# Layer 1 start-up: the three-way split of the node table moved into the first bucket group, with the matching buffer, load and wait order

A Trainium2 kernel in raw Bass, reviewed for correctness before it was run.

## The reference

~~~python
import numpy as np
import jax
import jax.numpy as jnp
def _softmax(x, axis=-1):
    return jax.nn.softmax(x, axis=axis)
def _gelu(x):
    return jax.nn.gelu(x, approximate=True)
def _silu(x):
    return jax.nn.silu(x)
def _sigmoid(x):
    return jax.nn.sigmoid(x)
def _layernorm(x, axis=-1, eps=1e-05):
    m = jnp.mean(x, axis=axis, keepdims=True)
    v = jnp.var(x, axis=axis, keepdims=True)
    return (x - m) / jnp.sqrt(v + eps)
def _scatter_add(tgt, idx, src, axis=0):
    return tgt.at[idx].add(src)
def _segment_sum(src, seg, n):
    return jax.ops.segment_sum(src, seg, n)
kernel_name = 'mk_gnn_preln_d2_gnn_r8_d22651'
def setup_inputs(seed: int=0):
    np.random.seed(seed)
    _w = jnp.asarray
    def _rec_inputs():
        import jax
        import jax.numpy as jnp
        _gk = jax.random.key(seed)
        x = -0.0005121 + 1.001 * jax.random.normal(jax.random.fold_in(_gk, 1), (6250, 64), jnp.float32)
        _s = jax.random.randint(jax.random.fold_in(_gk, 2), (100000,), 0, 6250, jnp.int32)
        _d = jax.random.randint(jax.random.fold_in(_gk, 3), (100000,), 0, 6250, jnp.int32)
        _loop = jnp.arange(6250, dtype=jnp.int32)
        src = jnp.concatenate([_s, _d, _loop])
        dst = jnp.concatenate([_d, _s, _loop])
        _o = jnp.argsort(dst, stable=True)
        src = src[_o]
        dst = dst[_o]
        edge_attr_16 = 0.000312547 + 1.00004 * jax.random.normal(jax.random.fold_in(_gk, 11), (206250, 16), jnp.float32)
        edge_attr_64 = -6.74381e-05 + 0.999835 * jax.random.normal(jax.random.fold_in(_gk, 12), (206250, 64), jnp.float32)
        return (x, src, dst, edge_attr_16, edge_attr_64)
    x, src, dst, edge_attr_16, edge_attr_64 = _rec_inputs()
    def _L0_gnn_setup():
        import jax, jax.numpy as jnp
        import numpy as np
        N_NODES = 6250
        N_EDGES = 125000
        IN_SIZE = 64
        OUT_SIZE = 64
        EDGE_DIM = 16
        BN_EPS = 1e-05
        GIN_EPS = 0.0
        key = jax.random.key(seed)
        ks = jax.random.split(key, 10)
        s = 1.0 / np.sqrt(IN_SIZE)
        return {'x': jax.random.normal(ks[0], (N_NODES, IN_SIZE), dtype=jnp.float32), 'edge_index': jax.random.randint(ks[1], (2, N_EDGES), 0, N_NODES, dtype=jnp.int64), 'edge_attr': jax.random.normal(ks[2], (N_EDGES, EDGE_DIM), dtype=jnp.float32), 'W_edge': jax.random.uniform(ks[3], (IN_SIZE, EDGE_DIM), jnp.float32, -s, s), 'b_edge': jnp.zeros((IN_SIZE,), jnp.float32), 'W1': jax.random.uniform(ks[4], (OUT_SIZE, IN_SIZE), jnp.float32, -s, s), 'b1': jnp.zeros((OUT_SIZE,), jnp.float32), 'gamma': jnp.ones((OUT_SIZE,), jnp.float32), 'beta': jnp.zeros((OUT_SIZE,), jnp.float32), 'W2': jax.random.uniform(ks[5], (OUT_SIZE, OUT_SIZE), jnp.float32, -1.0 / np.sqrt(OUT_SIZE), 1.0 / np.sqrt(OUT_SIZE)), 'b2': jnp.zeros((OUT_SIZE,), jnp.float32)}
    _L0_gnn_all = _L0_gnn_setup()
    _L0_gnn_in = {k: v for k, v in _L0_gnn_all.items() if k in ('W_edge', 'b_edge', 'W1', 'b1', 'gamma', 'beta', 'W2', 'b2')}
    del _L0_gnn_all
    def _L1_gnn_setup():
        import jax, jax.numpy as jnp
        import numpy as np
        N_NODES = 6250
        N_EDGES = 156250
        D_NODE = 64
        D_EDGE = 64
        M_OUT = 64
        U_OUT = 64
        key = jax.random.key(seed)
        k1, k2, k3, k4, k5, k6 = jax.random.split(key, 6)
        H = jax.random.normal(k1, (N_NODES, D_NODE), dtype=jnp.float32)
        Xe = jax.random.normal(k2, (N_EDGES, D_EDGE), dtype=jnp.float32)
        id_Xe = jax.random.randint(k3, (2, N_EDGES), 0, N_NODES, dtype=jnp.int64)
        M_W = jax.random.normal(k4, (M_OUT, D_NODE + D_EDGE), dtype=jnp.float32) * 0.05
        M_b = jnp.zeros((M_OUT,), dtype=jnp.float32)
        U_W = jax.random.normal(k5, (U_OUT, D_NODE + M_OUT), dtype=jnp.float32) * 0.05
        U_b = jnp.zeros((U_OUT,), dtype=jnp.float32)
        return {'H': H, 'Xe': Xe, 'id_Xe': id_Xe, 'M_W': M_W, 'M_b': M_b, 'U_W': U_W, 'U_b': U_b}
    _L1_gnn_all = _L1_gnn_setup()
    _L1_gnn_in = {k: v for k, v in _L1_gnn_all.items() if k in ('M_W', 'M_b', 'U_W', 'U_b')}
    del _L1_gnn_all
    return {'x': x, 'src': src, 'dst': dst, 'edge_attr_16': edge_attr_16, 'edge_attr_64': edge_attr_64, 'L0_gnn_W_edge': _L0_gnn_in['W_edge'], 'L0_gnn_b_edge': _L0_gnn_in['b_edge'], 'L0_gnn_W1': _L0_gnn_in['W1'], 'L0_gnn_b1': _L0_gnn_in['b1'], 'L0_gnn_gamma': _L0_gnn_in['gamma'], 'L0_gnn_beta': _L0_gnn_in['beta'], 'L0_gnn_W2': _L0_gnn_in['W2'], 'L0_gnn_b2': _L0_gnn_in['b2'], 'L1_gnn_M_W': _L1_gnn_in['M_W'], 'L1_gnn_M_b': _L1_gnn_in['M_b'], 'L1_gnn_U_W': _L1_gnn_in['U_W'], 'L1_gnn_U_b': _L1_gnn_in['U_b']}
def reference(x, src, dst, edge_attr_16, edge_attr_64, L0_gnn_W_edge, L0_gnn_b_edge, L0_gnn_W1, L0_gnn_b1, L0_gnn_gamma, L0_gnn_beta, L0_gnn_W2, L0_gnn_b2, L1_gnn_M_W, L1_gnn_M_b, L1_gnn_U_W, L1_gnn_U_b):
    import jax
    import jax.numpy as jnp
    def _L0_gnn_ref(x, edge_index, edge_attr, W_edge, b_edge, W1, b1, gamma, beta, W2, b2):
        import jax, jax.numpy as jnp
        import numpy as np
        N_NODES = 6250
        N_EDGES = 125000
        IN_SIZE = 64
        OUT_SIZE = 64
        EDGE_DIM = 16
        BN_EPS = 1e-05
        GIN_EPS = 0.0
        src = edge_index[0]
        dst = edge_index[1]
        ea = edge_attr @ W_edge.T + b_edge
        msg = jax.nn.relu(x[src] + ea)
        agg = jax.ops.segment_sum(msg, dst, num_segments=x.shape[0])
        h = (1.0 + GIN_EPS) * x + agg
        h = h @ W1.T + b1
        mean = jnp.mean(h, axis=0)
        var = jnp.var(h, axis=0)
        h = gamma * (h - mean) * jax.lax.rsqrt(var + BN_EPS) + beta
        h = jax.nn.relu(h)
        return h @ W2.T + b2
    def _L1_gnn_ref(H, Xe, id_Xe, M_W, M_b, U_W, U_b):
        import jax, jax.numpy as jnp
        import numpy as np
        N_NODES = 6250
        N_EDGES = 156250
        D_NODE = 64
        D_EDGE = 64
        M_OUT = 64
        U_OUT = 64
        features = H[id_Xe[0]]
        M_in = jnp.concatenate([features, Xe], axis=1)
        Y = jax.nn.relu(M_in @ M_W.T + M_b)
        Z = jax.ops.segment_sum(Y, id_Xe[1], num_segments=H.shape[0])
        U_in = jnp.concatenate([H, Z], axis=1)
        H_next = jax.nn.relu(U_in @ U_W.T + U_b)
        return H_next
    edge_index = jnp.stack([src, dst])
    h = jnp.maximum(_layernorm(x, axis=-1), 0.0)
    x = x + _L0_gnn_ref(h, edge_index, edge_attr_16, L0_gnn_W_edge, L0_gnn_b_edge, L0_gnn_W1, L0_gnn_b1, L0_gnn_gamma, L0_gnn_beta, L0_gnn_W2, L0_gnn_b2)
    h = jnp.maximum(_layernorm(x, axis=-1), 0.0)
    x = x + _L1_gnn_ref(h, edge_attr_64, edge_index, L1_gnn_M_W, L1_gnn_M_b, L1_gnn_U_W, L1_gnn_U_b)
    return x
_drawn_inputs = setup_inputs
def setup_inputs(seed=0):
    import zlib
    import numpy as np
    out = dict(_drawn_inputs(seed))
    spreads = {'L0_gnn_b_edge': (0.0, 0.417),
     'L0_gnn_b1': (0.0, 0.8),
     'L0_gnn_gamma': (1.0, 0.2),
     'L0_gnn_beta': (0.0, 0.329),
     'L0_gnn_b2': (0.0, 0.1),
     'L1_gnn_M_b': (0.0, 0.1),
     'L1_gnn_U_b': (0.0, 0.1)}
    factors = {}
    for name, (base, spread) in spreads.items():
        noise = np.random.default_rng([zlib.crc32(name.encode()), seed]).standard_normal(out[name].shape)
        drawn = base * np.exp(spread * noise) if base else spread * noise
        out[name] = jnp.asarray(drawn.astype(out[name].dtype))
    for name, factor in factors.items():
        out[name] = (out[name] * factor).astype(out[name].dtype)
    return out
~~~

## The kernel before

This version passed the check below.

Parts that the change does not touch are left out, as marked.

~~~python
from contextlib import ExitStack
import numpy as np
import concourse.bass as bass
from concourse import mybir
F32 = mybir.dt.float32
BF16 = mybir.dt.bfloat16
I32 = mybir.dt.int32
ALU = mybir.AluOpType
ACT = mybir.ActivationFunctionType
AX_X = mybir.AxisListType.X
N = 6250
D = 64
EDGES = 206250
EDGE_DIM = (16, 64)
KD = EDGE_DIM[0] + EDGE_DIM[1]
NODE_P = 125
NODE_COLS = N // NODE_P
P = 128
BUCKET = 31
PLAIN = 16
BATCH = BUCKET + PLAIN
TILES = 1645
BATCHES = TILES // BATCH
NB = BATCHES - 1
PARTS = BATCHES
AHEAD = 3
LAST_PREPARED = NB - 1 - AHEAD
WINDOW = 128
PLAIN_WINDOW = 72
CAP = 128
GROUP_ROWS = (CAP + 1) * NODE_COLS
META = D
ROW = 2 * (D + 2)
HALF_ROW = ROW // 2
CHUNK = 4
CHUNKS = [(t, min(CHUNK, BUCKET - t)) for t in range(0, BUCKET, CHUNK)]
PLAIN_CHUNKS = [(t, min(CHUNK, PLAIN - t)) for t in range(0, PLAIN, CHUNK)]
NPC = len(PLAIN_CHUNKS)
QUARTER = 2 * CHUNK
QUARTERS = [(t, min(QUARTER, BUCKET - t)) for t in range(0, BUCKET, QUARTER)]
NQ = len(QUARTERS)
HALF = 4
HALVES = [(j, min(HALF, NODE_COLS - j)) for j in range(0, NODE_COLS, HALF)]
UNIT = 2 * HALF
UNITS = [(j, min(UNIT, NODE_COLS - j)) for j in range(0, NODE_COLS, UNIT)]
NH = len(HALVES)
NU = len(UNITS)
LOAD_UNITS = 4
LOAD_PARTS = ((0, LOAD_UNITS * UNIT), (LOAD_UNITS * UNIT, NODE_COLS - LOAD_UNITS * UNIT))
PLAIN_UNITS = [(t, min(UNIT, PLAIN - t)) for t in range(0, PLAIN, UNIT)]
NV = len(PLAIN_UNITS)
NK = NU + NV
NL = NQ + NV
FIRST_LOADS = AHEAD * NQ
LAST_TILES = -(-EDGES // P) - NB * BATCH
GENERAL = (BATCH + 1) // 2
GENERAL_HALVES = ((0, GENERAL), (GENERAL, BATCH - GENERAL))
LEVELS = (16, 8, 4, 2, 1)
RANK_COLS = NODE_COLS + len(LEVELS)
ZEROS = 264
FAR = float(CAP * NODE_COLS)
ROUND = 1.5 * (1 << 23)
PASS_WINDOW = 512
PASSES = -(-N // PASS_WINDOW)
ACC_COLS = PASSES * PASS_WINDOW
GROUP = 8
GROUPS = [(j, min(GROUP, NODE_COLS - j)) for j in range(0, NODE_COLS, GROUP)]
NG = len(GROUPS)
COL_PAIRS = NODE_COLS // 2
START_GROUP = 4
START_GROUPS = [(q, min(START_GROUP, COL_PAIRS - q)) for q in range(0, COL_PAIRS, START_GROUP)]
STAT_CHUNK = 500
STAT_CHUNKS = [(c, min(STAT_CHUNK, N - c)) for c in range(0, N, STAT_CHUNK)]
LN_EPS = 1e-5
BN_EPS = 1e-5
assert NODE_P * NODE_COLS == N and TILES * P >= EDGES and BATCHES * BATCH == TILES and 0 < LAST_TILES <= PLAIN
assert NB + PARTS <= P and ACC_COLS >= N + WINDOW and len(CHUNKS) == 8 and NB % 2 == 0
assert all(nt % 2 == 0 for j, nt in UNITS + PLAIN_UNITS)
assert NK % 2 == 1 and NL % 2 == 0 and FIRST_LOADS % 2 == 0 and NPC == 2 * NV and NV == 2 and LAST_TILES > UNIT
PARAMS = {}
PARAM_COLS = 0
for _name, _width in (("identity", P), ("iota", WINDOW), ("ones", P), ("w_edge", D), ("b_edge", D), ("b2", D), ("m_b", D), ("w1_twice", 2 * D),
                      ("w2_twice", 2 * D), ("m_node_twice", 2 * D), ("m_edge", D), ("u_node_twice", 2 * D), ("u_sum", D),
                      ("b1", 1), ("u_b", 1), ("gamma", 1), ("beta", 1), ("eps", 1)):
    PARAMS[_name] = slice(PARAM_COLS, PARAM_COLS + _width)
    PARAM_COLS += _width
class DenseSems:
    def __init__(self, sem, layer):
# ... lines 89 to 146 left out
def build(nc, x, idx, dst, attr0, attr1, params, out):
    attrs = (attr0, attr1)
    table = [nc.dram_tensor(f"node_table_l{layer}", (N, D), F32, kind="Internal").ap() for layer in range(2)]
    acc_kept = [nc.dram_tensor(f"acc_kept_l{layer}", (D, N), F32, kind="Internal").ap() for layer in range(2)]
    store = nc.dram_tensor("edge_store", (NB * GROUP_ROWS, ROW), F32, kind="Internal").ap()
    store_groups = store.rearrange("(g r) c -> g r c", r=GROUP_ROWS)
    plain_store = nc.dram_tensor("plain_store", (PARTS, P, PLAIN * D), F32, kind="Internal").ap()
    src_store = nc.dram_tensor("src_store", (NB, NODE_P, NODE_COLS * P), BF16, kind="Internal").ap()
    with ExitStack() as ctx:
        def sb(name, shape, dt=F32):
            return ctx.enter_context(nc.sbuf_tensor(name, shape, dt))
        def ps(name, shape):
            return ctx.enter_context(nc.psum_tensor(name, shape, F32))
        def sem(name):
            return ctx.enter_context(nc.semaphore(name))
# ... lines 162 to 219 left out
        side = sb("side", [P, max(attr_cols + stage_cols, 2 * nodes_cols)])
        def cols(region, at, n, rows_n=P):
            return region[0:rows_n, at:at + n]
        def by_node(v):
            return v.rearrange("p (j d) -> p j d", d=D)
        def by_pair(v):
            return v.rearrange("f (q p) -> f q p", p=NODE_P)
        xc = [by_node(cols(arena, 0, nodes_cols, NODE_P)), by_node(cols(side, 0, nodes_cols, NODE_P))]
        sq = [by_node(cols(arena, nodes_cols, nodes_cols, NODE_P)), by_node(cols(side, nodes_cols, nodes_cols, NODE_P))]
        hT = [by_pair(cols(arena, 2 * nodes_cols, turned_cols)), by_pair(cols(arena, 2 * e_cols + turned_cols, turned_cols))]
        zh = by_pair(cols(arena, 2 * e_cols, turned_cols))
        at = 2 * nodes_cols + turned_cols
        idx_all = cols(arena, at, TILES).bitcast(I32)
        dst_all = cols(arena, at + TILES, TILES).bitcast(I32)
        attr_buf = cols(side, 0, attr_cols, KD).rearrange("k (s e) -> k s e", s=2)
        stage = cols(side, attr_cols, stage_cols).rearrange("p (c t r) -> p c t r", t=CHUNK, r=ROW)
        part = gathered_rows[0:NODE_P, plain_cols:plain_cols + 2 * GROUP * D].rearrange("p (s j d) -> p s j d", s=2, d=D)
        def by_tile(v):
            return v.rearrange("p (t d) -> p t d", d=D)
        rows = [by_tile(gathered_rows[:, s * plain_cols:(s + 1) * plain_cols]) for s in range(2)]
        plain_l1 = [cols(side, i * plain_cols, plain_cols) for i in range(2)]
        plain_part = [[plain_e[:, 0, :, :]] * 2, [by_tile(v) for v in plain_l1]]
        src_l1 = [v.bitcast(BF16) for v in (ranking[0:NODE_P, 0:NODE_COLS * P // 2], cols(side, nodes_cols, NODE_COLS * P // 2, NODE_P))]
        edge = [cols(arena, s * e_cols, e_cols).rearrange("p (j r) -> p j r", r=HALF_ROW) for s in range(2)]
        at = 2 * e_cols
        dst_match = cols(arena, at, 2 * UNIT * WINDOW).rearrange("p (s t w) -> p s t w", s=2, w=WINDOW)
        at += 2 * UNIT * WINDOW
        pre = cols(arena, at, 2 * UNIT * D).rearrange("p (s t d) -> p s t d", s=2, d=D)
        at += 2 * UNIT * D
        msg = cols(arena, at, 2 * UNIT * D).rearrange("p (s t d) -> p s t d", s=2, d=D)
        at += 2 * UNIT * D
        spread_src = cols(arena, at, UNIT * P).bitcast(BF16).rearrange("p (s h e) -> p s h e", s=2, h=2)
        at += UNIT * P
        src_match = cols(arena, at, UNIT * P).bitcast(BF16).rearrange("p (s h e) -> p s h e", s=2, h=2)
        attr_g = cols(arena, 0, GENERAL * P, D)
        pre_g = cols(arena, GENERAL * P, GENERAL * D)
        msg_g = cols(arena, GENERAL * (P + D), GENERAL * D)
        dst_match_g = cols(arena, GENERAL * (P + 2 * D), PASS_WINDOW)
        window_g = cols(arena, GENERAL * (P + 2 * D) + PASS_WINDOW, PASS_WINDOW, D)
        rows_g = cols(side, 0, GENERAL * D)
        ps_b = [ps(f"ps_b{s}", [P, 512]) for s in range(2)]
        ps_r = [ps(f"ps_r{s}", [P, 512]) for s in range(2)]
# ... lines 262 to 368 left out
        def _(sp):
# ... lines 370 to 404 left out
            def load_plain_l1(m, s):
                sp.dma_start(plain_l1[s], plain_store[bass.ds(m, 1)].rearrange("a p c -> (a p) c")).then_inc(plain_l1_landed[s], 16)
            def fill(g, s):
                to = store_groups[bass.ds(g, 1), 0:CAP * NODE_COLS, :].rearrange("a (p r) c -> p (a r c)", p=P)
# ... lines 409 to 421 left out
            def store_src(g, p, u):
                j, nt = UNITS[u]
                slot = (p + u) % 2
                sp.wait_ge(src_matched, halves(g, min(2 * u + 1, NH - 1)))
                sp.sem_inc(sp_released, 1)
                sp.dma_start(src_store[bass.ds(g, 1), :, j * P:(j + nt) * P].rearrange("a p e -> (a p) e"),
                             src_match[0:NODE_P, slot, :, :].rearrange("p h e -> p (h e)")[:, 0:nt * P]).then_inc(src_stored[slot], 16)
            def load_src_part(g, p, k):
                j, nj = LOAD_PARTS[k]
                sp.dma_start(src_l1[p][:, j * P:(j + nj) * P], src_store[bass.ds(g, 1), :, j * P:(j + nj) * P]
                             .rearrange("a p e -> (a p) e")).then_inc(src_landed[p][k], 16)
            def store_nodes(layer):
                rows_of = table[layer].rearrange("(p j) d -> p j d", j=NODE_COLS)
                for g, (j, m) in enumerate(GROUPS):
                    sp.wait_ge(rows_ready[layer], g + 1)
                    sp.dma_start(rows_of[:, j:j + m, :], sq[layer][:, j:j + m, :]).then_inc(table_stored[layer], 16)
            def keep_acc(layer):
                sp.wait_ge(lower_started[layer], len(START_GROUPS))
                sp.wait_ge(upper_started[layer], len(START_GROUPS))
                sp.dma_start(acc_kept[layer], acc[:, 0:N]).then_inc(acc_stored[layer], 16)
            def general(layer):
                e, d, first = e_general, dense_sems[layer], layer * BATCHES
                sp.wait_ge(d.accumulated, NB + PARTS + 1)
                sp.wait_ge(acc_stored[layer], 16)
                sp.dma_start(acc[:, 0:N], acc_kept[layer]).then_inc(e.acc_landed, 16)
                with sp.Fori(0, BATCHES) as b:
# ... lines 448 to 486 left out
            fill(3, 1)
            sp.wait_ge(split_done[0], NG)
            sp.wait_ge(table_stored[0], 16 * NG)
            sp.wait_ge(turned[0], NG)
            sp.wait_ge(marks_set, 2)
            group_landed(0)
# ... lines 493 to 501 left out
            def next_edges(m, s):
                group_landed(m + 2)
                sp.wait_ge(dense_sems[0].rows_used, units(m, NU - 1) + 2)
                sp.sem_inc(sp_released, 1)
                load_edges(m + 2, s)
# ... lines 507 to 532 left out
            if_general(sp, lambda: general(0))
            sp.wait_ge(dense_sems[0].rows_used, NB * NU + 2)
            for g in range(2):
                for k in range(2):
                    load_edges_part(g, g, k)
            sp.wait_ge(slots_ready, NB + 1)
            for slot in range(2):
                sp.wait_ge(src_stored[slot], NB // 2 * NU * 16)
            for k in range(2):
                load_src_part(0, 0, k)
            sp.wait_ge(dense_sems[0].plain_used, plain_units(PARTS - 1, NV - 1))
            for m in range(2):
                load_plain_idx(m, m)
            store_nodes(1)
            keep_acc(1)
            sp.wait_ge(plain_stored, PARTS * 16 + 16)
            sp.wait_ge(turned[1], NG)
            for m in range(2):
                load_plain_l1(m, m)
            sp.wait_ge(table_stored[1], 16 * NG)
            for k in range(2):
                load_src_part(1, 1, k)
            def next_group(m, s):
                for k, u in enumerate((LOAD_UNITS - 1, NU - 1)):
                    sp.wait_ge(dense_sems[1].rows_used, units(m, u) + 2)
                    sp.sem_inc(sp_released, 1)
                    load_edges_part(m + 2, s, k)
            def next_plain(m, s):
                sp.wait_ge(dense_sems[1].plain_used, plain_units(m, NV - 1))
                sp.sem_inc(sp_released, 1)
                load_plain_l1(m + 2, s)
# ... lines 564 to 569 left out
            next_group(0, 0)
            with sp.Fori(0, (NB - 4) // 2) as n:
                for s in range(2):
                    turn_l1(n, s)
# ... lines 574 to 581 left out
        def _(pool):
            pool.memset(zeros[:, :], 0.0).then_inc(memsets_done, 1)
            pool.memset(w_both[:, :], 0.0).then_inc(memsets_done, 1)
            pool.memset(stage[:, :, :, 2 * D + 2:ROW], 0.0).then_inc(memsets_done, 1)
            pool.memset(acc[:, N:ACC_COLS], 0.0).then_inc(memsets_done, 1)
            pool.wait_ge(memsets_done, 4)
            def scatter(m, s, c):
                t, nt = CHUNKS[c]
# ... lines 590 to 594 left out
            def fill_buckets(m, s, turn):
                pool.wait_ge(slots_ready, m + 2)
                pool.wait_ge(filled[s], turn * 16 + 16)
                for c in range(len(CHUNKS)):
                    pool.wait_ge(evacuated_n, evacuated(m, c))
                    pool.sem_inc(pool_released, 1)
                    scatter(m, s, c)
            def gather_plain(layer, n, s):
                m = n * 2 + s
                pool.wait_ge(plain_idx_landed[s], idx_count(layer, n, s))
                for v, nt in enumerate(plain_tiles(m)):
                    pool.wait_ge(dense_sems[layer].plain_used, m * NV + (v + 1))
                    pool.sem_inc(pool_released, 1)
                    for i in range(v * UNIT, v * UNIT + nt):
# ... lines 609 to 612 left out
            for g in range(AHEAD):
                fill_buckets(g, g % 2, g // 2)
            pool.wait_ge(split_done[0], NG)
            pool.wait_ge(table_stored[0], 16 * NG)
            with pool.Fori(0, LAST_PREPARED // 2) as n:
                for s in range(2):
# ... lines 619 to 622 left out
            for m in range(LAST_PREPARED + 1, PARTS):
                gather_plain(0, m // 2, m % 2)
            def general(layer):
                e, first = e_general, layer * BATCHES
                with pool.Fori(0, BATCHES) as b:
                    for half, (at, nt) in enumerate(GENERAL_HALVES):
                        pool.wait_ge(e.batch_landed, ((b + first) * 2 + half) * 48 + 48)
                        pool.sem_inc(pool_released, 1)
                        for t in range(nt):
                            pool.indirect_dma_start(
                                out=rows_g[:, t * D:(t + 1) * D], out_offset=None, in_=table[layer],
                                in_offset=bass.IndirectOffsetOnAxis(ap=slot_idx[:, 0, t:t + 1], axis=0),
                            ).then_inc(e.rows_landed, 16)
            if_general(pool, lambda: general(0))
            pool.wait_ge(turned[0], NG)
            for g, (j, m) in enumerate(GROUPS):
                pool.wait_ge(mean_done[1], g + 1)
                pool.tensor_tensor(xc[1][:, j:j + m, :], xs[:, j:j + m, :], spread(ln_mean[:, j:j + m], m),
                                   ALU.subtract).then_inc(centred[1], 1)
            pool.wait_ge(split_done[1], NG)
            pool.wait_ge(table_stored[1], 16 * NG)
            with pool.Fori(0, NB // 2) as n:
                for s in range(2):
                    gather_plain(1, n, s)
            gather_plain(1, NB // 2, 0)
            if_general(pool, lambda: general(1))
        @block.scalar
        def _(act):
            act.sem_inc(copied, 2)
            for d in dense_sems:
                act.sem_inc(d.relu_done, 2)
# ... lines 654 to 675 left out
            def copy_turned(layer, g):
                j, m = GROUPS[g]
                act.wait_ge(turned[layer], g + 1)
                act.activation(hT[layer][:, j // 2:(j + m) // 2, :],
                               ps_b[g % 2][:, 0:512].rearrange("f (q p) -> f q p", p=P)[:, 0:m // 2, 0:NODE_P],
                               ACT.Copy).then_inc(turn_copied[layer], 1)
            def high(layer, g):
                j, m = GROUPS[g]
                act.wait_ge(rows_ready[layer], g + 1)
                act.activation(tab[:, j:j + m, 0, :], sq[layer][:, j:j + m, :], ACT.Copy).then_inc(high_done, 1)
            def middle(layer, g):
                j, m = GROUPS[g]
                act.wait_ge(rest_done, layer * NG + g + 1)
# ... lines 689 to 732 left out
            def relu(layer, step, slot, nt):
                d = dense_sems[layer]
                act.wait_ge(d.scattered, step + 1)
                act.activation(msg[:, slot, 0:nt, :], pre[:, slot, 0:nt, :], ACT.Relu).then_inc(d.relu_done, 1)
            def load_src_part(g, p, k):
                j, nj = LOAD_PARTS[k]
                act.dma_start(src_l1[p][:, j * P:(j + nj) * P], src_store[bass.ds(g, 1), :, j * P:(j + nj) * P]
                              .rearrange("a p e -> (a p) e")).then_inc(src_landed[p][k], 16)
            def begin(layer):
                read_meta(layer, 0, 0, 0)
                if layer == 0:
                    for i in range(2):
                        copy_spread(0, 0, i)
            def first_group(layer):
                for u, (j, nt) in enumerate(UNITS):
                    if layer == 0:
                        for i in range(2 * u + 2, min(2 * u + 4, NH)):
                            copy_spread(0, 0, i)
                    act.wait_ge(dense_sems[layer].rows_used, units(0, u) + 2)
                    relu(layer, u, u % 2, nt)
                    if layer == 1 and u in (LOAD_UNITS - 1, NU - 1):
                        load_src_part(2, 0, u // LOAD_UNITS)
                read_meta(layer, 1, 0, 1)
                if layer == 0:
                    for i in range(2):
                        copy_spread(1, 1, i)
            def dense_turn(layer, n, s, more=False, first=False, last=False, bank=None):
                d, m = dense_sems[layer], n * 2 + s
                at, par, p = first_step(m), (1 + s) % 2, 1 - s
                for u, (j, nt) in enumerate(UNITS):
                    if u == 0 and not first:
                        copy_window(layer, m * 2 - 1, 1, at - NK + (NU - 1), WINDOW)
                    if u == 2:
                        copy_window(layer, m * 2, 0, at - 1, WINDOW if first else PLAIN_WINDOW)
                        read_plain(layer, m)
                    if layer == 0:
# ... lines 769 to 842 left out
            for s in range(2):
                dense_turn(0, 0, s, more=True, first=s == 0, bank=s)
            with act.Fori(1, LAST_PREPARED // 2) as n:
                for s in range(2):
                    dense_turn(0, n, s, more=True, bank=s)
            for m in range(LAST_PREPARED, NB - 1):
                dense_turn(0, m // 2, m % 2, more=m <= LAST_PREPARED, last=m == NB - 2, bank=0)
            for m in range(NB - 1, PARTS):
                last_plain(0, m)
            last_windows(0)
            if_general(act, lambda: general(0))
            act.wait_ge(bn_v, 1)
            act.activation(bn_t[:, 0:1], bn_mv[:, 1:2], ACT.Sqrt, bias=prm("eps", D)).then_inc(bn_std, 1)
            act.wait_ge(bn_v, 5)
            for step in range(-1, NG + 4):
                if step + 1 < NG:
                    j, m = GROUPS[step + 1]
                    for h in range(2):
                        act.activation(zh[h * D:(h + 1) * D, j // 2:(j + m) // 2, :],
                                       acc_pairs[:, h, j // 2:(j + m) // 2, :], ACT.Relu,
                                       scale=bn_t[:, 2:3], bias=bn_t[:, 4:5]).then_inc(bn_h, 1)
                if 2 <= step < NG + 2:
                    copy_turned(1, step - 2)
                if 1 <= step <= NG:
                    root(1, step - 1)
                if 0 <= step < NG:
                    square(1, step)
                if 3 <= step < NG + 3:
                    high(1, step - 3)
                if step >= 4:
                    middle(1, step - 4)
            act.wait_ge(bn_h, 2 * NG)
            start_acc(1)
            begin(1)
            first_group(1)
            for s in range(2):
                dense_turn(1, 0, s, first=s == 0)
            with act.Fori(1, (NB - 4) // 2) as n:
                for s in range(2):
                    dense_turn(1, n, s)
            for m in range(NB - 4, NB - 1):
                dense_turn(1, m // 2, m % 2, last=m == NB - 2)
            for m in range(NB - 1, PARTS):
# ... lines 886 to 889 left out
        def _(pe):
            def turn(layer, g):
# ... lines 892 to 895 left out
                for i in range(m // 2):
                    last = pe.transpose(ps_b[g % 2][:, i * P:i * P + NODE_P],
                                        xc[layer][:, j + 2 * i:j + 2 * i + 2, :].rearrange("p h d -> p (h d)"),
                                        prm("identity", NODE_P)[:, 0:NODE_P])
                last.then_inc(turned[layer], 1)
            def node_rows(to, features, weights, g):
                j, m = GROUPS[g]
# ... lines 903 to 930 left out
            def project(m, s, c, slot, loads):
# ... lines 932 to 935 left out
                else:
                    pe.wait_ge(evacuated_n, evacuated(m, c - 2) if c else evacuated(m, 7) - 16)
                    if c == 0 and (not isinstance(m, int) or m >= AHEAD):
                        pe.wait_ge(plain_staged, plain_chunks(m - (AHEAD + 1), NPC - 1))
# ... lines 940 to 985 left out
            def scatter_unit(layer, step, slot, u, w):
                scatter(layer, step, slot, UNITS[u][1], w, WINDOW, u == 0, u == NU - 1)
            def scatter_plain(layer, step, slot, v, w):
                scatter(layer, step, slot, PLAIN_UNITS[v][1], w, PLAIN_WINDOW, v == 0, v == NV - 1)
# ... lines 990 to 992 left out
                pe.wait_ge(d.accumulated, w + 1)
                pe.sem_inc(pe_released, 1)
                pe.matmul(ps_post[layer][:, 0:width], (prm("w1_twice", D)[:, 0:D], u_both[:, :])[layer], window[0:sum_rows[layer], slot, 0:width],
                          start=True, stop=True).then_inc(d.weighted, 1)
            def first_group(layer):
                for i in range(NH):
                    u = i // 2
                    if layer == 1 and i % (2 * LOAD_UNITS) == 0:
                        pe.wait_ge(src_landed[0][u // LOAD_UNITS], 16)
                    gather(layer, 0, 0, i)
                    if layer == 0 and i + 2 < NH:
                        spread_marks(0, 0, i + 2)
                    if (i % 2 == 1 or i == NH - 1) and u >= 2:
                        scatter_unit(layer, u - 2, u % 2, u - 2, 0)
                if layer == 0:
                    for i in range(2):
                        spread_marks(1, 1, i)
            def dense_turn(layer, n, s, more=False, first=False, last=False, bank=None):
                m = n * 2 + s
# ... lines 1012 to 1103 left out
            pe.wait_ge(bases_set, 1)
            pe.wait_ge(split_done[0], NG)
            for i in range(2):
                spread_marks(0, 0, i)
# ... lines 1108 to 1136 left out
                    node_rows(ps_r[g % 2], zh, "w2_twice", g).then_inc(w2_done, 1)
                if step >= 2:
                    g = step - 2
                    pe.wait_ge(turn_copied[1], g + 1)
                    if g >= 2:
                        pe.wait_ge(rows_ready[1], g - 1)
                    node_rows(ps_p[g % 2], hT[1], "m_node_twice", g).then_inc(table_mm, 1)
            pe.wait_ge(x1_done, NG)
            start_acc(1)
            pe.wait_ge(split_done[1], NG)
            first_group(1)
            for s in range(2):
                dense_turn(1, 0, s, first=s == 0)
            with pe.Fori(1, (NB - 2) // 2) as n:
                for s in range(2):
                    dense_turn(1, n, s)
            dense_turn(1, (NB - 2) // 2, 0, last=True)
            for m in range(NB - 1, PARTS):
                last_plain(1, m)
# ... lines 1156 to 1166 left out
        def _(dve):
# ... lines 1168 to 1189 left out
            def norm(layer, g):
# ... lines 1191 to 1194 left out
                dve.scalar_tensor_tensor(out=xc[layer][:, j:j + m, :], in0=xc[layer][:, j:j + m, :], scalar=0.0,
                                         in1=spread(ln_inv[:, j:j + m], m), op0=ALU.max, op1=ALU.mult)\
                    .then_inc(normed[layer], 1)
            def rest(layer, g):
                j, m = GROUPS[g]
                dve.wait_ge(high_done, layer * NG + g + 1)
                dve.tensor_tensor(part[:, g % 2, 0:m, :], sq[layer][:, j:j + m, :], tab[:, j:j + m, 0, :], ALU.subtract)\
                    .then_inc(rest_done, 1)
            def low(layer, g):
                j, m = GROUPS[g]
                dve.wait_ge(middle_done, layer * NG + g + 1)
                dve.tensor_tensor(tab[:, j:j + m, 2, :], part[:, g % 2, 0:m, :], tab[:, j:j + m, 1, :], ALU.subtract)\
                    .then_inc(split_done[layer], 1)
            def mark(g0, g1, first):
                where = slice(g0 * BUCKET, g1 * BUCKET)
# ... lines 1210 to 1269 left out
            def slots(m, s, used=True):
# ... lines 1271 to 1276 left out
                dve.wait_ge(rank_step, m * 13 + 12)
                dve.tensor_scalar(slot_f[:, :], rank[:, :], float(CAP), float(NODE_COLS), ALU.min, ALU.mult).then_inc(rank_step, 1)
                dve.tensor_reduce(rank_top[:, bass.ds(m, 1)], rank[:, :], AX_X, ALU.max).then_inc(rank_top_set, 1)
                dve.wait_ge(rank_step, m * 13 + 13)
# ... lines 1281 to 1347 left out
            def plain_step(layer, n, s, v, step, slot):
# ... lines 1349 to 1352 left out
                if layer == 0:
                    dve.wait_ge(plain_staged, plain_chunks(m, 2 * v + 1))
                else:
                    dve.wait_ge(plain_l1_landed[s], n * 16 + 16)
                dve.wait_ge(d.relu_done, step + 1)
                dve.tensor_tensor(pre[:, slot, 0:nt, :], rows[s][:, t:t + nt, :], plain_part[layer][s][:, t:t + nt, :],
                                  ALU.add).then_inc(d.plain_used, 1)
                match_dst(layer, step, slot, nt, plain_rel[:, t:t + nt], PLAIN_WINDOW)
            def first_group(layer):
                if layer == 0:
                    for i in range(2):
                        match_src(0, 0, 0, i)
                for u in range(NU):
                    if layer == 0:
                        for i in range(2 * u + 2, min(2 * u + 4, NH)):
                            match_src(0, 0, 0, i)
                    bucket_step(layer, 0, 0, u, u, u % 2)
                if layer == 0:
                    for i in range(2):
                        match_src(1, 0, 1, i)
            def dense_turn(layer, n, s, more=False, first=False, last=False):
                m = n * 2 + s
                at, par, g, gn, p = first_step(m), (1 + s) % 2, m + 1, n + s, 1 - s
                for u in range(NU):
                    if layer == 0:
                        for i in range(2 * u + 2, min(2 * u + 4, NH)):
                            match_src(g, gn, p, i)
                    bucket_step(layer, g, p, u, at + u, (par + u) % 2)
                    if more and u == 0:
                        match_columns(m + AHEAD, 1 - s)
                    if more and u == 1:
                        rank_in_row(m + AHEAD, 1 - s)
                    if more and u == 2:
                        slots(m + AHEAD, 1 - s)
                    if u == 2 and not first:
                        accumulate(layer, m * 2 - 1, m, WINDOW)
                    if u == 4:
                        accumulate(layer, m * 2, 0 if first else m + (NB - 1), WINDOW if first else PLAIN_WINDOW)
                for v in range(NV):
                    if layer == 0 and v == 1 and not last:
                        for i in range(2):
                            match_src(m + 2, n + 1, s, i)
                    plain_step(layer, n, s, v, at + (NU + v), (par + NU + v) % 2)
            def last_plain(layer, m):
                at = first_step(NB - 1) + (m - (NB - 1)) * NV
                for v in range(NV):
                    plain_step(layer, m // 2, m % 2, v, at + v, (at + v) % 2)
                    if v == 0:
                        accumulate(layer, NB + m - 2, m if m == NB - 1 else NB + m - 2, WINDOW if m == NB - 1 else PLAIN_WINDOW)
            def last_windows(layer):
                for m in range(NB - 1, PARTS):
# ... lines 1404 to 1474 left out
            for step in range(NG + 3):
# ... lines 1476 to 1488 left out
                if step >= 3:
                    low(0, step - 3)
                if 2 <= step < NG + 2:
                    rest(0, step - 2)
                if step == 5:
                    slots(2, 0)
            window_ends()
            start_acc(0)
            dve.wait_ge(centred[0], NG)
            dve.tensor_tensor(xs[:, :, :], xs[:, :, :],
                              prm("b2", NODE_P).unsqueeze(1).broadcast_to([NODE_P, NODE_COLS, D]), ALU.add)\
                .then_inc(b2_added, 1)
            dve.wait_ge(lower_started[0], len(START_GROUPS))
            dve.wait_ge(acc_stored[0], 16)
            dve.wait_ge(memsets_done, 4)
            first_group(0)
            for s in range(2):
                dense_turn(0, 0, s, more=True, first=s == 0)
            with dve.Fori(1, LAST_PREPARED // 2) as n:
                for s in range(2):
                    dense_turn(0, n, s, more=True)
            dense_turn(0, LAST_PREPARED // 2, 0, more=True)
            dve.wait_ge(rank_top_set, NB)
# ... lines 1512 to 1523 left out
            dve.bn_aggr(bn_mv[:, :], bn[:, :, :]).then_inc(bn_v, 1)
            dve.wait_ge(bn_std, 1)
            dve.reciprocal(bn_t[:, 1:2], bn_t[:, 0:1]).then_inc(bn_v, 1)
            dve.wait_ge(bn_v, 2)
            dve.tensor_tensor(bn_t[:, 2:3], bn_t[:, 1:2], prm("gamma", D), ALU.mult).then_inc(bn_v, 1)
            dve.wait_ge(bn_v, 3)
            dve.tensor_tensor(bn_t[:, 3:4], bn_t[:, 2:3], bn_mv[:, 0:1], ALU.mult).then_inc(bn_v, 1)
            dve.wait_ge(bn_v, 4)
            dve.tensor_tensor(bn_t[:, 4:5], prm("beta", D), bn_t[:, 3:4], ALU.subtract).then_inc(bn_v, 1)
            for step in range(NG + 4):
                if step < NG:
                    j, m = GROUPS[step]
                    dve.wait_ge(b2_added, 1)
                    dve.wait_ge(w2_done, step + 1)
                    dve.tensor_tensor(xs[:, j:j + m, :], xs[:, j:j + m, :],
                                      ps_r[step % 2][0:NODE_P, 0:m * D].rearrange("p (j d) -> p j d", d=D),
                                      ALU.add).then_inc(x1_done, 1)
                    dve.wait_ge(x1_done, step + 1)
                    mean(1, step)
# ... lines 1543 to 1545 left out
                    norm(1, step - 1)
                if 2 <= step < NG + 2:
                    g = step - 2
                    j, m = GROUPS[g]
                    dve.wait_ge(table_mm, g + 1)
                    dve.tensor_tensor(sq[1][:, j:j + m, :],
                                      ps_p[g % 2][0:NODE_P, 0:m * D].rearrange("p (j d) -> p j d", d=D),
                                      prm("m_b", NODE_P).unsqueeze(1).broadcast_to([NODE_P, m, D]), ALU.add)\
                        .then_inc(rows_ready[1], 1)
                if step >= 4:
                    low(1, step - 4)
                if 3 <= step < NG + 3:
                    rest(1, step - 3)
                if 1 <= step < NG:
                    norm(1, step - 1)
            start_acc(1)
            dve.wait_ge(lower_started[1], len(START_GROUPS))
            dve.wait_ge(acc_stored[1], 16)
            first_group(1)
            for s in range(2):
                dense_turn(1, 0, s, first=s == 0)
            with dve.Fori(1, (NB - 2) // 2) as n:
                for s in range(2):
                    dense_turn(1, n, s)
            dense_turn(1, (NB - 2) // 2, 0, last=True)
            for m in range(NB - 1, PARTS):
                last_plain(1, m)
# ... lines 1573 to 1581 left out
def laid_out(x, src, dst, edge_attr_16, edge_attr_64, L0_gnn_W_edge, L0_gnn_b_edge, L0_gnn_W1, L0_gnn_b1,
# ... lines 1583 to 1599 left out
    put("iota", np.tile(np.arange(WINDOW, dtype=np.float32), (P, 1)))
# ... lines 1601 to 1603 left out
    put("b_edge", np.tile(L0_gnn_b_edge, (P, 1)))
    put("w1_twice", twice(L0_gnn_W1.T))
    put("w2_twice", twice(L0_gnn_W2.T))
    put("b2", np.tile(L0_gnn_b2, (P, 1)))
    put("m_node_twice", twice(L1_gnn_M_W[:, :D].T))
    put("m_b", np.tile(L1_gnn_M_b, (P, 1)))
    put("m_edge", L1_gnn_M_W[:, D:].T)
    put("u_node_twice", twice(L1_gnn_U_W[:, :D].T))
    put("u_b", np.tile(L1_gnn_U_b, 2)[:, None])
    put("u_sum", L1_gnn_U_W[:, D:].T)
    put("b1", np.tile(L0_gnn_b1, 2)[:, None])
# ... lines 1615 to 1625 left out
def kernel(**inputs):
# ... lines 1627 to 1630 left out
    ins = [nc.dram_tensor(name, a.shape, mybir.dt.from_np(a.dtype), kind="ExternalInput").ap()
           for name, a in arrays.items()]
    out = nc.dram_tensor("out", (NODE_P, NODE_COLS, D), F32, kind="ExternalOutput").ap()
# ... lines 1634 to 1637 left out
~~~

## The change

The layer-1 split of the node rows into high, middle and low BF16 parts used to finish before the first group could start. The change pipelines that split with the first group, one column group ahead of each gather, so PE waits only for the columns it is about to read. The layer-1 source marks and plain edge rows swap places in `side`, so the marks' new place is free as soon as the transposes end. The first plain gather starts once the table is stored, and DVE waits for the saved accumulator only just before its first accumulation.

~~~diff
--- before.py
+++ after.py
@@ -75,8 +75,9 @@
 BN_EPS = 1e-5
 assert NODE_P * NODE_COLS == N and TILES * P >= EDGES and BATCHES * BATCH == TILES and 0 < LAST_TILES <= PLAIN
 assert NB + PARTS <= P and ACC_COLS >= N + WINDOW and len(CHUNKS) == 8 and NB % 2 == 0
 assert all(nt % 2 == 0 for j, nt in UNITS + PLAIN_UNITS)
+assert NG == NU and GROUP == UNIT
 assert NK % 2 == 1 and NL % 2 == 0 and FIRST_LOADS % 2 == 0 and NPC == 2 * NV and NV == 2 and LAST_TILES > UNIT
 PARAMS = {}
 PARAM_COLS = 0
 for _name, _width in (("identity", P), ("iota", WINDOW), ("ones", P), ("w_edge", D), ("b_edge", D), ("b2", D), ("m_b", D), ("w1_twice", 2 * D),
@@ -236,11 +237,11 @@
         part = gathered_rows[0:NODE_P, plain_cols:plain_cols + 2 * GROUP * D].rearrange("p (s j d) -> p s j d", s=2, d=D)
         def by_tile(v):
             return v.rearrange("p (t d) -> p t d", d=D)
         rows = [by_tile(gathered_rows[:, s * plain_cols:(s + 1) * plain_cols]) for s in range(2)]
-        plain_l1 = [cols(side, i * plain_cols, plain_cols) for i in range(2)]
+        plain_l1 = [cols(side, nodes_cols + i * plain_cols, plain_cols) for i in range(2)]
         plain_part = [[plain_e[:, 0, :, :]] * 2, [by_tile(v) for v in plain_l1]]
-        src_l1 = [v.bitcast(BF16) for v in (ranking[0:NODE_P, 0:NODE_COLS * P // 2], cols(side, nodes_cols, NODE_COLS * P // 2, NODE_P))]
+        src_l1 = [v.bitcast(BF16) for v in (ranking[0:NODE_P, 0:NODE_COLS * P // 2], cols(side, 0, NODE_COLS * P // 2, NODE_P))]
         edge = [cols(arena, s * e_cols, e_cols).rearrange("p (j r) -> p j r", r=HALF_ROW) for s in range(2)]
         at = 2 * e_cols
         dst_match = cols(arena, at, 2 * UNIT * WINDOW).rearrange("p (s t w) -> p s t w", s=2, w=WINDOW)
         at += 2 * UNIT * WINDOW
@@ -544,15 +545,16 @@
             for m in range(2):
                 load_plain_idx(m, m)
             store_nodes(1)
             keep_acc(1)
+            sp.wait_ge(turned[1], NG)
+            for k in range(2):
+                load_src_part(1, 1, k)
             sp.wait_ge(plain_stored, PARTS * 16 + 16)
-            sp.wait_ge(turned[1], NG)
+            sp.wait_ge(table_stored[1], 16 * NG)
+            sp.wait_ge(split_done[1], NG)
             for m in range(2):
                 load_plain_l1(m, m)
-            sp.wait_ge(table_stored[1], 16 * NG)
-            for k in range(2):
-                load_src_part(1, 1, k)
             def next_group(m, s):
                 for k, u in enumerate((LOAD_UNITS - 1, NU - 1)):
                     sp.wait_ge(dense_sems[1].rows_used, units(m, u) + 2)
                     sp.sem_inc(sp_released, 1)
@@ -638,11 +640,13 @@
             for g, (j, m) in enumerate(GROUPS):
                 pool.wait_ge(mean_done[1], g + 1)
                 pool.tensor_tensor(xc[1][:, j:j + m, :], xs[:, j:j + m, :], spread(ln_mean[:, j:j + m], m),
                                    ALU.subtract).then_inc(centred[1], 1)
+            pool.wait_ge(table_stored[1], 16 * NG)
+            gather_plain(1, 0, 0)
             pool.wait_ge(split_done[1], NG)
-            pool.wait_ge(table_stored[1], 16 * NG)
-            with pool.Fori(0, NB // 2) as n:
+            gather_plain(1, 0, 1)
+            with pool.Fori(1, NB // 2) as n:
                 for s in range(2):
                     gather_plain(1, n, s)
             gather_plain(1, NB // 2, 0)
             if_general(pool, lambda: general(1))
@@ -747,8 +751,14 @@
                 for u, (j, nt) in enumerate(UNITS):
                     if layer == 0:
                         for i in range(2 * u + 2, min(2 * u + 4, NH)):
                             copy_spread(0, 0, i)
+                    else:
+                        for g in range(u + 1, min(u + 3, NG)) if u == 0 else range(u + 2, min(u + 3, NG)):
+                            high(1, g)
+                            middle(1, g - 1)
+                        if u == NU - 2:
+                            middle(1, NG - 1)
                     act.wait_ge(dense_sems[layer].rows_used, units(0, u) + 2)
                     relu(layer, u, u % 2, nt)
                     if layer == 1 and u in (LOAD_UNITS - 1, NU - 1):
                         load_src_part(2, 0, u // LOAD_UNITS)
@@ -853,9 +863,9 @@
             if_general(act, lambda: general(0))
             act.wait_ge(bn_v, 1)
             act.activation(bn_t[:, 0:1], bn_mv[:, 1:2], ACT.Sqrt, bias=prm("eps", D)).then_inc(bn_std, 1)
             act.wait_ge(bn_v, 5)
-            for step in range(-1, NG + 4):
+            for step in range(-1, NG + 2):
                 if step + 1 < NG:
                     j, m = GROUPS[step + 1]
                     for h in range(2):
                         act.activation(zh[h * D:(h + 1) * D, j // 2:(j + m) // 2, :],
@@ -866,14 +876,11 @@
                 if 1 <= step <= NG:
                     root(1, step - 1)
                 if 0 <= step < NG:
                     square(1, step)
-                if 3 <= step < NG + 3:
-                    high(1, step - 3)
-                if step >= 4:
-                    middle(1, step - 4)
             act.wait_ge(bn_h, 2 * NG)
             start_acc(1)
+            high(1, 0)
             begin(1)
             first_group(1)
             for s in range(2):
                 dense_turn(1, 0, s, first=s == 0)
@@ -998,8 +1005,10 @@
                 for i in range(NH):
                     u = i // 2
                     if layer == 1 and i % (2 * LOAD_UNITS) == 0:
                         pe.wait_ge(src_landed[0][u // LOAD_UNITS], 16)
+                    if layer == 1 and i % 2 == 0:
+                        pe.wait_ge(split_done[1], u + 1)
                     gather(layer, 0, 0, i)
                     if layer == 0 and i + 2 < NH:
                         spread_marks(0, 0, i + 2)
                     if (i % 2 == 1 or i == NH - 1) and u >= 2:
@@ -1142,9 +1151,8 @@
                         pe.wait_ge(rows_ready[1], g - 1)
                     node_rows(ps_p[g % 2], hT[1], "m_node_twice", g).then_inc(table_mm, 1)
             pe.wait_ge(x1_done, NG)
             start_acc(1)
-            pe.wait_ge(split_done[1], NG)
             first_group(1)
             for s in range(2):
                 dense_turn(1, 0, s, first=s == 0)
             with pe.Fori(1, (NB - 2) // 2) as n:
@@ -1365,8 +1373,14 @@
                 for u in range(NU):
                     if layer == 0:
                         for i in range(2 * u + 2, min(2 * u + 4, NH)):
                             match_src(0, 0, 0, i)
+                    else:
+                        for g in range(u + 1, min(u + 3, NG)) if u == 0 else range(u + 2, min(u + 3, NG)):
+                            rest(1, g)
+                            low(1, g - 1)
+                        if u == NU - 2:
+                            low(1, NG - 1)
                     bucket_step(layer, 0, 0, u, u, u % 2)
                 if layer == 0:
                     for i in range(2):
                         match_src(1, 0, 1, i)
@@ -1386,8 +1400,10 @@
                         slots(m + AHEAD, 1 - s)
                     if u == 2 and not first:
                         accumulate(layer, m * 2 - 1, m, WINDOW)
                     if u == 4:
+                        if first:
+                            dve.wait_ge(acc_stored[layer], 16)
                         accumulate(layer, m * 2, 0 if first else m + (NB - 1), WINDOW if first else PLAIN_WINDOW)
                 for v in range(NV):
                     if layer == 0 and v == 1 and not last:
                         for i in range(2):
@@ -1498,9 +1514,8 @@
             dve.tensor_tensor(xs[:, :, :], xs[:, :, :],
                               prm("b2", NODE_P).unsqueeze(1).broadcast_to([NODE_P, NODE_COLS, D]), ALU.add)\
                 .then_inc(b2_added, 1)
             dve.wait_ge(lower_started[0], len(START_GROUPS))
-            dve.wait_ge(acc_stored[0], 16)
             dve.wait_ge(memsets_done, 4)
             first_group(0)
             for s in range(2):
                 dense_turn(0, 0, s, more=True, first=s == 0)
@@ -1529,9 +1544,9 @@
             dve.wait_ge(bn_v, 3)
             dve.tensor_tensor(bn_t[:, 3:4], bn_t[:, 2:3], bn_mv[:, 0:1], ALU.mult).then_inc(bn_v, 1)
             dve.wait_ge(bn_v, 4)
             dve.tensor_tensor(bn_t[:, 4:5], prm("beta", D), bn_t[:, 3:4], ALU.subtract).then_inc(bn_v, 1)
-            for step in range(NG + 4):
+            for step in range(NG + 2):
                 if step < NG:
                     j, m = GROUPS[step]
                     dve.wait_ge(b2_added, 1)
                     dve.wait_ge(w2_done, step + 1)
@@ -1551,17 +1566,13 @@
                     dve.tensor_tensor(sq[1][:, j:j + m, :],
                                       ps_p[g % 2][0:NODE_P, 0:m * D].rearrange("p (j d) -> p j d", d=D),
                                       prm("m_b", NODE_P).unsqueeze(1).broadcast_to([NODE_P, m, D]), ALU.add)\
                         .then_inc(rows_ready[1], 1)
-                if step >= 4:
-                    low(1, step - 4)
-                if 3 <= step < NG + 3:
-                    rest(1, step - 3)
                 if 1 <= step < NG:
                     norm(1, step - 1)
             start_acc(1)
             dve.wait_ge(lower_started[1], len(START_GROUPS))
-            dve.wait_ge(acc_stored[1], 16)
+            rest(1, 0)
             first_group(1)
             for s in range(2):
                 dense_turn(1, 0, s, first=s == 0)
             with dve.Fori(1, (NB - 2) // 2) as n:
~~~

## The check

The check is the build for the chip, then a run in the instruction-level simulator with its race detector on. The run must end, and the outputs must be finite and agree with the reference within bounds. The ways it can end:

A. it passes
B. a data race: two accesses to the same memory (SBUF, PSUM or DRAM) that nothing orders, a PSUM bank conflict among them
C. a semaphore race: a wait that different increments can meet, or an increment or clear that is not ordered with a wait and can change what the wait sees
D. deadlock or hang: instructions wait on each other for ever, whether the build finds the cycle, the simulator stops, or the run times out
E. NaN or inf turns up in an output or on the way
F. wrong values: finite, but they differ from the reference by more than the check allows
G. a read of memory that was never written or still holds another tile's data, or an access out of bounds
H. the build refuses the kernel: no space, an operand or instruction that the hardware rules do not allow, or a check of the builder such as low-precision accumulation
I. the chip stops the program with an error

## The review, before the run

**Split against gather (most rewired).** NG = NU = 7 and GROUP = UNIT = 8, so unit u reads exactly the columns of group u.
- DVE issues rest0, rest1, low0, rest2, low1 and bucket 0. It then issues rest(u+2), low(u+1) and bucket u for u = 1 to 4. low6 comes at u = 5, and u = 6 adds nothing.
- ACT mirrors this with high0, high1, middle0, high2, middle1 and relu 0, then high(u+2) and middle(u+1). middle6 comes at u = 5.
- Every group is split exactly once, so `split_done[1]` reaches 7.
- `pe.wait_ge(split_done[1], u + 1)` implies low u, which waits for middle u. Middle u follows rest u and high u, so all three parts of `tab` are complete.

**Deadlock.**
- high(u+2) needs relu(u-1), which needs bucket u-1. DVE has already issued that before rest(u+2).
- Bucket u needs gather u, which needs low u from the previous DVE trip, or from the same trip before bucket 0.
- PE issues scatter(u-2) after gather u, and relu u needs that scatter. No cycle.
- SP's new `split_done[1]` wait comes after `keep_acc(1)`. The first two edge groups and the first source group are already issued, so the first group does not need SP past that point.

**PSUM.** The first layer-1 gather now waits for low0. On DVE, low0 follows `start_acc(1)` and the last `rows_ready`. On ACT, middle0 follows `start_acc(1)`. Earlier PSUM readers have therefore finished before gather writes.

**`side`.**
- `nodes_cols` is 3200. `src_l1[1]` takes columns 0 to 3200 over `xc[1]`, whose last reader is the transpose, covered by `turned[1]`.
- `plain_l1` takes 3200 to 5248 of at least 6400, over `sq[1]`. Its last readers are the table stores (`table_stored[1]`), and high and rest (`split_done[1]` at NG). SP waits for both. `keep_acc` no longer covers those reads, so the added wait is needed and present.
- `src_stored` and `plain_stored` are still waited for before their loads.

**`gathered_rows`.** `part` is columns 1024 to 2048, which is `rows[1]`. The early `gather_plain(1, 0, 0)` writes `rows[0]` only, after `table_stored[1]`. `gather_plain(1, 0, 1)` waits for all splits. With NB = 34, the loop 1 to 16 plus m = 34 still covers 35 parts.

**`acc`.** `first` skips the accumulation at u == 2, so the one at u == 4 is the first write. It now follows `acc_stored`. SP issues that save without depending on the first group.

**Layer-0 side effect of the later wait.** `dst_match` and `pre` (6600 to 9672) overlay `hT[0]` (6400 to 9525). The old wait also implied that the start matmuls had finished. The remaining order includes the kept `lower_started[0]` wait, and `match_src`, which consumes marks spread by PE and copied by ACT. PE's spreading and ACT's copying should both follow `start_acc(0)`, but those lines are left out.

In layer 1, `hT[1]` starts at 9725, beyond what DVE writes. `zh` is covered by `w2_done`. `msg` does overlay `hT[1]`, but relu follows `rows_used`, which follows both DVE's start and the gathers.

**Least trusted place.** low0 reads `part` slot 0, and rest2 overwrites that slot as the very next DVE instruction. Its only wait, `high_done`, says nothing about low0. ACT's middle0 read is covered, because low0 waited for it.

This leaves a write after a read on one in-order engine. The VectorE page's measured hazard is read-after-write, and an in-order stream reads before a later instruction's write. A detector that demanded completion here would report a race. Later pairs are ordered: rest3 and onward wait for a high that follows a relu of a later DVE bucket.

**Numerics, shapes and trip counts.** The arithmetic is unchanged. The DVE and ACT loops cut to `NG + 2` still cover norm, root, `copy_turned` and the table rows.

A 0.72, B 0.15, C 0.02, D 0.05, E 0.01, F 0.02, G 0.02, H 0.01, I 0.00

Forecast: A

## The result

The version failed with a data race.

~~~text
RaceCondition: Single-core race (core 0)
WRITE(gathered_rows) without proper synchronization with prior op READ(gathered_rows) which is DVE instruction #1901, but this WRITE is only synchronized with DVE instructions through #1899.
Prior Instruction I-13837 : DVE TensorTensor wait:S[middle_done]>=8 out=[dt.bfloat16@tab_set+128:[[9600, 125], [192, 8], [1, 64]]] in=[dt.float32@gathered_rows_set+1024:[[2048, 125], [1, 512]], dt.bfloat16@tab_set+64:[[9600, 125], [192, 8], [1, 64]]] op=AluOpType.subtract  update:S[split_done_l1]++1
Current Instruction I-13839 : DVE TensorTensor wait:S[high_done]>=10 out=[dt.float32@gathered_rows_set+1024:[[2048, 125], [1, 512]]] in=[dt.float32@side_set+4224:[[6400, 125], [1, 512]], dt.bfloat16@tab_set+3072:[[9600, 125], [192, 8], [1, 64]]] op=AluOpType.subtract  update:S[rest_done]++1
~~~

## The repair

A later version passed the same check. Against the failing version:

~~~diff
--- before.py
+++ after.py
@@ -1200,18 +1200,20 @@
                 dve.wait_ge(std_done, layer * NG + g + 1)
                 dve.reciprocal(ln_inv[:, j:j + m], ln_std[:, j:j + m]).then_inc(inv_done, 1)
                 dve.wait_ge(inv_done, layer * NG + g + 1)
                 dve.scalar_tensor_tensor(out=xc[layer][:, j:j + m, :], in0=xc[layer][:, j:j + m, :], scalar=0.0,
                                          in1=spread(ln_inv[:, j:j + m], m), op0=ALU.max, op1=ALU.mult)\
                     .then_inc(normed[layer], 1)
             def rest(layer, g):
                 j, m = GROUPS[g]
                 dve.wait_ge(high_done, layer * NG + g + 1)
+                if layer == 1 and g >= 2:
+                    dve.wait_ge(split_done[1], g - 1)
                 dve.tensor_tensor(part[:, g % 2, 0:m, :], sq[layer][:, j:j + m, :], tab[:, j:j + m, 0, :], ALU.subtract)\
                     .then_inc(rest_done, 1)
             def low(layer, g):
                 j, m = GROUPS[g]
                 dve.wait_ge(middle_done, layer * NG + g + 1)
                 dve.tensor_tensor(tab[:, j:j + m, 2, :], part[:, g % 2, 0:m, :], tab[:, j:j + m, 1, :], ALU.subtract)\
                     .then_inc(split_done[layer], 1)
             def mark(g0, g1, first):
                 where = slice(g0 * BUCKET, g1 * BUCKET)
~~~

## Why

**The two instructions.** The tool's operands and semaphore values identify both.

- The prior READ waits for `middle_done` >= 8. In `low`, `layer * NG + g + 1` with layer 1 and NG = 7 gives g = 0, so this is `low(1, 0)`. It reads `gathered_rows` from column 1024, which is `part` slot 0, because `plain_cols` is 16 × 64 = 1024.
- The current WRITE waits for `high_done` >= 10, so g = 2 and this is `rest(1, 2)`. Its input starts at `side` + 4224 = 3200 + 16 × 64, which is column 16 of `sq[1]`, the start of group 2. It writes `part[:, g % 2, ...]`, and 2 % 2 is slot 0 again.

**Why nothing ordered them.** The new code in `first_group` calls `rest(1, g)` and then `low(1, g - 1)`. With the `rest(1, 0)` placed before it, DVE's order is rest0, rest1, low0, rest2, low1, then the first bucket step.

Before its write, rest2 has only `dve.wait_ge(high_done, layer * NG + g + 1)`. ACT's order is high0, high1, middle0, high2. The newest DVE work that high2 implies is therefore what middle0 waited for: `rest_done` >= 8, which is rest0. The wait inside low0 itself leads back to rest0 as well.

Counting DVE data instructions back from low0 = #1901 gives rest1 = #1900 and rest0 = #1899. This agrees with "only synchronized with DVE instructions through #1899". The checker does not take program order on DVE as ordering the read before the write.

**Why the earlier version passed.** Its loop called `low(1, step - 4)` and then `rest(1, step - 3)`, so the order was low0, rest1, low1, rest2.

There low1 waits for middle1, middle1 waits for rest1, and rest1 stands after low0 on DVE. By the time rest2 ran, DVE had passed a wait that implied low0 was done. Layer 0 still calls `low(0, step - 3)` before `rest(0, step - 2)`. Exchanging the two calls removed this chain without touching any wait in `rest` or `low`.

**The repair.** The lines that cure it are `if layer == 1 and g >= 2:` and `dve.wait_ge(split_done[1], g - 1)`.

- `low(1, g)` increments `split_done[1]` on completion, so a count of g - 1 means low0 to low(g-2) are done. For rest2 the count is 1, which is low0, the instruction in the report. In general low(g-2) is the last reader in `low` of the slot that rest(g) overwrites.
- The wait cannot hang. Low(g-2) stands before rest(g) in DVE's code: low0 directly before rest2, and low1 before bucket 0 and rest3.
- It is a real completion order and does more than silence the check.
- Layer 0 needs no such wait, because its call order still gives the chain.

The shown repair changes nothing else, and that version passed. The moved `side` buffers, the SP and Pool waits, the later `acc_stored` wait and PE's `split_done[1]` wait were therefore not faults under this check.

**Not settled.** The run stopped at the first race. Whether rest3 to rest6 would also have been reported without the new wait is not run. A high on ACT that follows a relu of a later bucket may already order them, but the bodies that show it are partly left out. Restoring low before rest in the first group might also have sufficed (not run).

## On a chip

Harm on a chip is not shown and looks unlikely. The Trainium skill's "VectorE: DVE Perf Modes" page measures stale data for a same-engine read after a write, while this is a write after a read by two consecutive instructions of one in-order engine. Nothing shown measures that direction, so the checker's objection is the only evidence of a fault.

## The review in hindsight

The review found the exact pair. It called "low0 reads `part` slot 0, and rest2 overwrites that slot as the very next DVE instruction" the least trusted place, and noted that `high_done` "says nothing about low0". It then chose A and gave B 0.15.

The step that went wrong was to settle the forecast with "an in-order stream reads before a later instruction's write". Nothing shown contradicts that as a statement about the engine, but the check asks for a completed wait. The review did say that a detector demanding completion "would report a race", yet left B at 0.15.

The old loop would have helped. With `low(1, step - 4)` before `rest(1, step - 3)`, low1's wait on middle1 implied rest1 and so low0. The passing version thus had a semaphore chain at this spot. Its pass was no evidence that the detector tolerates bare program order, and the change visibly broke that chain.

The other orderings the review closed agree with the repaired version, which passed with only this wait added.

## What to carry to other kernels

When a software pipeline's calls are reordered, redo the reuse check for every double-buffered slot. The old order may have supplied a completion wait through another engine that no line names. For each overwrite, ask which semaphore the writer has passed that implies the slot's last reader is done, even when both are on the same engine. In this check, program order on DVE did not count as that order for a write after a read.
